# A change to a kernel

A Trainium2 kernel in raw Bass. Each change is traced through the code before it is run; then its result is given, and at the end why.

## The inputs

From the reference program:

~~~python
kernel_name = 'mk_gnn_preln_d1_gnn_r8_6732b0'
~~~

The reference program's inputs, by name, type and shape:

~~~text
x: float32 [12500, 256]
src: int32 [212500]
dst: int32 [212500]
edge_attr_128: float32 [212500, 128]
node_vec1: float32 [12500, 1]
node_vec1_n2: float32 [12500, 1]
L0_gnn_z_in: float32 [512, 256]
L0_gnn_z_out: float32 [512, 256]
L0_gnn_W_cent: float32 [1, 256]
L0_gnn_b_cent: float32 [256]
L0_gnn_W_vor: float32 [1, 256]
L0_gnn_b_vor: float32 [256]
L0_gnn_W_sum: float32 [128, 256]
L0_gnn_b_sum: float32 [256]
~~~

## The kernel

This version passes the check below. Parts that the changes do not touch are left out, as marked.

~~~python
from contextlib import ExitStack
import concourse.bass as bass
from concourse import mybir
ALU = mybir.AluOpType
AXIS = mybir.AxisListType
ACT = mybir.ActivationFunctionType
F32 = mybir.dt.float32
BF16 = mybir.dt.bfloat16
F16 = mybir.dt.float16
I32 = mybir.dt.int32
P = 128
TABLES = 0
QUAD = 4
LOAD_TILES = 5
EDGE_SLOTS = 6
NODE_P = 125
WIDE_P = 112
STORE_WINDOWS = 6
X_WINDOWS = 5
HEAD = 100
EPS = 1e-5
SEGMENT_QUADS = (25, 175, 130, 86)
ROW_GROUPS = (2, 2, 2, 2)
SORT_WINDOWS = 100
PIECE_SLOTS = 11
# ... lines 26 to 53 stand in the diff
    E, F = edge.shape
    DEG = z_in.shape[0]
    KZ = DEG // P
    FULL = E // P
    REST = E - FULL * P
    NT = FULL + (REST > 0)
    NQ = -(-NT // QUAD)
    NW = N // NODE_P
    SW = SORT_WINDOWS
    LOC = NODE_P
    ROW, SUM, KEY = F + 2, F + 1, F + 1
    NTP = NQ * QUAD
    NLOAD = FULL // LOAD_TILES
    assert N == NW * NODE_P and NODE_P <= P and NW <= P and F == P and NW == SW
    assert NT % QUAD == 1 and REST > 0 and FULL % LOAD_TILES == 0 and DEG % P == 0
    assert NW % X_WINDOWS == 0 and DEG <= 2048 and sum(SEGMENT_QUADS) == NQ and SW * QUAD <= 512
    NS = len(SEGMENT_QUADS)
    quad0 = [sum(SEGMENT_QUADS[:s]) for s in range(NS + 1)]
    def segment_of(q):
        return max(s for s in range(NS) if quad0[s] <= q)
    edges_in = [(quad0[s + 1] - quad0[s]) * QUAD * P if s + 1 < NS else E - quad0[s] * QUAD * P for s in range(NS)]
    assert max(edges_in) + P < MARK and all(q * QUAD % LOAD_TILES == 0 for q in quad0[:NS])
    rows_in = [P * g for g in ROW_GROUPS]
    GMAX = max(ROW_GROUPS)
    pieces = [-(-(edges_in[s] // rows_in[s] + SW) // STAGE) * STAGE for s in range(NS)]
    piece0 = [sum(pieces[:s]) for s in range(NS + 1)]
    CMAX = max(pieces)
# ... lines 81 to 86 stand in the diff
        return sum(1 for c in range(min(n, FULL)) if c // LOAD_TILES % EDGE_SLOTS == slot)
    key_chunks = [(0, 0, HEAD), (0, HEAD, NTP // 2), (0, NTP // 2, NT), (1, 0, NTP // 2), (1, NTP // 2, NT)]
    KEYS = len(key_chunks)
    SRC_KEYS = 3
    assert HEAD >= SEGMENT_QUADS[0] * QUAD
    side = [[] for _ in range(NQ)]
    LAG = INDEX_RING + 2
    todo = {"totals": [(segment_of(h), ("totals", h, 0)) for h in range(quad0[1], NQ)],
# ... lines 95 to 100 stand in the diff
    backlog = [0.0, 0.0, 0.0]
    def cost(item):
        return COST[f"piece{ROW_GROUPS[item[1]]}" if item[0] == "piece" else item[0]]
    def put(q, item):
        side[q].append(item)
        for e in range(3):
            backlog[e] += cost(item)[e]
    put(0, ("lists", 0, 0))
    for i in range(1, SRC_KEYS):
        put(i - 1, ("keys", i, 0))
    for i in range(SRC_KEYS, KEYS):
        put(quad0[1] + i - SRC_KEYS, ("keys", i, 0))
    for s in range(1, NS):
        put(quad0[s] - 4, ("starts", s, 0))
        put(quad0[s] - 3, ("lists", s, 0))
    backlog = [0.0, 0.0, 0.0]
    for q in range(2, NQ):
        s = segment_of(q)
        for e in range(3):
            backlog[e] = max(0.0, backlog[e] + BASE[e] - BUDGET)
        left = [x for x in todo["totals"] if x[0] == s + 1]
        if left and q >= quad0[s] + 1:
            for _ in range(min(-(-len(left) // max(1, quad0[s + 1] - 5 - q)), len(left))):
# ... lines 124 to 131 stand in the diff
            while q >= KEYS1 and todo[line] and not (line == "node" and todo["stats"]):
                item = todo[line][0][1]
                kind = item[0]
                if max(backlog[e] + min(COST[kind][e], BUDGET) for e in range(3)) > BUDGET + BACKLOG:
                    break
# ... lines 137 to 144 stand in the diff
            return ctx.enter_context(nc.sbuf_tensor(name, shape, dt))
        def sem(name):
            return ctx.enter_context(nc.semaphore(name))
        base = sb("base", [P, NW, D])
        work = base[:, :, :].rearrange("p a b -> p (a b)")
# ... lines 150 to 164 stand in the diff
        hot_t = sb("hot_t", [P, COUNT_RING, 2, SW, 2], BF16)
        ident = sb("ident", [P, P])
        before_b = sb("before_b", [P, P], BF16)
        after_b = sb("after_b", [P, P], BF16)
        unmark_b = sb("unmark_b", [P, P], BF16)
        ones_b = sb("ones_b", [P, P], BF16)
        ones_f = sb("ones_f", [P, 1])
# ... lines 172 to 175 left out
        iota_h = sb("iota_h", [P, LOC, 2], BF16)
        iota_c = sb("iota_c", [P, CMAX], F16)
        junk = sb("junk", [P, QUAD, SW], BF16)
        pos_f = sb("pos_f", [P, 4, QUAD])
        pos_i = sb("pos_i", [P, INDEX_RING, QUAD], I32)
        counts = sb("counts", [P, max(SW * QUAD, CMAX)])
        upto = sb("upto", [P, max(SW * QUAD, CMAX)])
        start_of = sb("start_of", [P, 2, SW * QUAD])
        lists = sb("lists", [P, 5, SW])
        n_int = sb("n_int", [P, 2, SW], I32)
        cols = sb("cols", [P, 2])
        row_f = counts[:, 0:CMAX]
        step = upto[:, 0:CMAX]
# ... lines 189 to 195 stand in the diff
        sumT = sb("sumT", [P, 2, LOC])
        vec_cols = sb("vec_cols", [P, 2, NW])
        rows_b = sb("rows_b", [P, 5, D])
        w_sb = sb("w_sb", [P, D])
        stats = sb("stats", [P, 2, 6])
        meanvar = sb("meanvar", [P, NW, 2])
        rstd = sb("rstd", [P, 3, NW])
# ... lines 203 to 208 stand in the diff
        ps_rank = bank[0][:, 0:SW * QUAD]
        ps_total = bank[1]
        ps_piece = [bank[2], bank[3], bank[5]]
        iota_ps = bank[4][:, 0:LOC]
        ps_in_count = bank[6][0:LOC, 0:NW]
        ps_sumT = bank[0:2]
        ps_y = bank[6:8]
        s_src_in = sem("s_src_in")
        s_dst_in = sem("s_dst_in")
        s_const_in = sem("s_const_in")
        s_fill_out = sem("s_fill_out")
        s_edge = [sem(f"s_edge{i}") for i in range(EDGE_SLOTS)]
        s_edge_last = sem("s_edge_last")
        s_x = [sem(f"s_x{i}") for i in range(NW // X_WINDOWS)]
        s_scatter = [sem(f"s_scatter{i}") for i in range(EDGE_SLOTS)]
        s_scatter_last = sem("s_scatter_last")
# ... lines 225 to 232 stand in the diff
        s_keys = sem("s_keys")
        s_chain = sem("s_chain")
        s_hot_t = sem("s_hot_t")
        s_snap = sem("s_snap")
        s_sumT = sem("s_sumT")
        s_sumT_sb = sem("s_sumT_sb")
        s_total = sem("s_total")
# ... lines 240 to 246 left out
        s_lists = sem("s_lists")
# ... lines 248 to 252 left out
        s_row_key = sem("s_row_key")
        s_hot_n = sem("s_hot_n")
        s_piece = sem("s_piece")
# ... lines 256 to 263 left out
        s_out_deg = sem("s_out_deg")
        s_bias = sem("s_bias")
# ... lines 266 to 268 left out
        s_node = sem("s_node")
        s_y = sem("s_y")
        s_added = sem("s_added")
        def by_partition(ap):
            return ap.rearrange("(p w) d -> p w d", w=NW)
        def wait_scattered(eng, n):
            for slot in range(EDGE_SLOTS):
                if scattered(slot, n):
                    eng.wait_ge(s_scatter[slot], 16 * scattered(slot, n))
            if n > FULL:
                eng.wait_ge(s_scatter_last, 16)
        def wait_sums(eng, n):
            stores = -(-n // STAGE)
# ... lines 282 to 311 stand in the diff
            sp.dma_start(src_i[:, 0:FULL], src[0:FULL * P].rearrange("(p t) -> p t", p=P)).then_inc(s_src_in, 16)
            def load_edges(g):
                if g >= EDGE_SLOTS:
                    sp.wait_ge(s_scatter[g % EDGE_SLOTS], 16 * LOAD_TILES * (g // EDGE_SLOTS))
                sp.dma_start(edge_ring[:, g % EDGE_SLOTS, :, 0:F],
                             edge[0:FULL * P, :].rearrange("(p t) f -> p t f", p=P)[
                                 :, g * LOAD_TILES:(g + 1) * LOAD_TILES, :]).then_inc(s_edge[g % EDGE_SLOTS], 16)
            load_edges(0)
            sp.dma_start(dst_i[:, 0:FULL], dst[0:FULL * P].rearrange("(p t) -> p t", p=P)).then_inc(s_dst_in, 16)
            for g in range(1, EDGE_SLOTS):
                load_edges(g)
            sp.wait_ge(s_cleared, 1)
            sp.dma_start(edge_last[0:REST, 0:F], edge[FULL * P:E, :]).then_inc(s_edge_last, 16)
            for s in range(NS):
                sp.dma_start(area[s][edges_in[s]:edges_in[s] + rows_in[s], :].rearrange("(p k) f -> p (k f)", p=P),
                             fill[:, 0:ROW_GROUPS[s] * ROW]).then_inc(s_fill_out, 16)
            for k, v in enumerate((cent, vor)):
                sp.dma_start(vec_cols[0:NODE_P, k, :], v.rearrange("(p w) o -> p (w o)", w=NW)).then_inc(s_const_in, 16)
            for k, v in enumerate((w_cent, w_vor, b_cent, b_vor, b_sum)):
                row = v if k < 2 else v.rearrange("(o d) -> o d", o=1)
                sp.dma_start(rows_b[:, k, :], row[0].partition_broadcast(P)).then_inc(s_const_in, 16)
            sp.dma_start(w_sb[:, :], w_sum).then_inc(s_const_in, 16)
            def x_windows(i):
# ... lines 335 to 340 stand in the diff
                    if -(-(g - EDGE_SLOTS + 1) * LOAD_TILES // QUAD) + LOAD_AHEAD == q:
                        load_edges(g)
                if X0 <= q < X0 + 2 * len(s_x) and (q - X0) % 2 == 0:
# ... lines 344 to 358 stand in the diff
                    sp.dma_start(by_partition(out)[p0:p1, w0:w1, :], base[p0:p1, w0:w1, :]).then_inc(s_out, 16)
            sp.wait_ge(s_out, 16 * 2 * (len(store_start) - 1))
        @block.gpsimd
        def _(pool):
            g = nc.gpsimd
            g.iota(pid[:, :], pattern=[[0, 1]], base=0, channel_multiplier=1,
                   allow_small_or_imprecise_dtypes=True).then_inc(s_made, 1)
            g.iota(iota_n[:, :], pattern=[[1, P]], base=0, channel_multiplier=0,
                   allow_small_or_imprecise_dtypes=True).then_inc(s_made, 1)
            g.iota(iota_h[:, :, :], pattern=[[1, LOC], [0, 2]], base=0, channel_multiplier=0,
                   allow_small_or_imprecise_dtypes=True).then_inc(s_made, 1)
            g.iota(iota_c[:, :], pattern=[[1, CMAX]], base=0, channel_multiplier=0,
                   allow_small_or_imprecise_dtypes=True).then_inc(s_made, 1)
            for q in range(NQ):
                pool.wait_ge(s_index, q + 1)
                for t in tiles(q):
                    c = q * QUAD + t
                    index = pos_i[:, q % INDEX_RING, t:t + 1]
                    rows = area[segment_of(q)][:, :]
                    if c < FULL:
                        load, slot, at = c // LOAD_TILES, c // LOAD_TILES % EDGE_SLOTS, c % LOAD_TILES
                        if at == 0:
                            pool.wait_ge(s_row_key, load + 1)
                        g.indirect_dma_start(rows, bass.IndirectOffsetOnAxis(index, 0), edge_ring[:, slot, at, :],
                                             None).then_inc(s_scatter[slot], 16)
                    else:
# ... lines 385 to 404 stand in the diff
            chained = [0]
            def mark(ins):
                chained[0] += 1
                ins.then_inc(s_chain, 1)
                return chained[0]
            def need(count):
                dve.wait_ge(s_chain, count)
            def link(ins):
                need(mark(ins))
            link(v.memset(fill, -1.0))
            v.memset(src_i[:, FULL:NT], 0)
            v.memset(dst_i[:, FULL:NT], 0)
            v.memset(edge_ring[:, :, :, F:SUM], 1.0)
            v.memset(edge_last[:, F:SUM], 1.0)
            v.memset(dst_parts[:, :, NT:NTP], -1.0)
            v.memset(src_w[:, NT:NTP], -1.0)
            v.memset(key_f[:, NT:NTP], 0.0)
            v.memset(mark_col[:, :], -MARK)
            v.memset(ones_b[:, :], 1.0).then_inc(s_cleared, 1)
            link(v.memset(ones_f[:, :], 1.0))
# ... lines 425 to 465 left out
            def totals(h):
                if h >= COUNT_RING:
                    dve.wait_ge(s_total, h - COUNT_RING + 1)
                hot_tiles(hot_t[:, h % COUNT_RING, :, :, :], src_w, h, SW).then_inc(s_hot_t, 1)
            def by_window(ap):
                return ap.rearrange("p (g w t) -> p w g t", g=2, t=2)
            def starts(s):
                dve.wait_ge(s_total, quad0[s + 1])
                if s >= 2:
                    dve.wait_ge(s_rank, quad0[s - 1] + 1)
                many = counts[:, 0:SW * QUAD]
                v.tensor_copy(many.rearrange("p (w g t) -> p w g t", g=2, t=2),
                              by_window(ps_total[:, 0:SW * QUAD])).then_inc(s_snap, 1)
                dve.wait_ge(s_snap, s + 1)
                link(v.tensor_tensor_scan(upto[:, 0:SW * QUAD], ones_f[:, 0:1].to_broadcast([P, SW * QUAD]),
                                           many, 0.0, ALU.mult, ALU.add))
                v.tensor_tensor(start_of[:, s % 2, :], upto[:, 0:SW * QUAD], many, ALU.subtract).then_inc(s_starts, 1)
                dve.wait_ge(s_starts, s + 1)
            def make_lists(s):
                b = s % 2
                C = pieces[s]
                first = start_of[:, b, :].rearrange("p (w t) -> p w t", t=QUAD)[:, :, 0]
                many, ends, begins, origin, change = (lists[:, i, :] for i in range(5))
                v.tensor_scalar(n_int[:, 0, SW - 1:SW], first[:, SW - 1:SW], -1.0, edges_in[s] + rows_in[s] - 1.0,
                                ALU.mult, ALU.add)
                link(v.scalar_tensor_tensor(out=n_int[:, 0, 0:SW - 1], in0=first[:, 1:SW], scalar=rows_in[s] - 1.0,
                                            in1=first[:, 0:SW - 1], op0=ALU.add, op1=ALU.subtract))
                link(v.tensor_scalar(n_int[:, 1, :], n_int[:, 0, :], -rows_in[s], None, ALU.bitwise_and))
                link(v.tensor_scalar(many, n_int[:, 1, :], 1.0 / rows_in[s], 1.0, ALU.mult, ALU.max))
                link(v.tensor_tensor_scan(ends, ones_f[:, 0:1].to_broadcast([P, SW]), many, 0.0, ALU.mult, ALU.add))
                link(v.tensor_tensor(begins, ends, many, ALU.subtract))
# ... lines 497 to 504 stand in the diff
                v.tensor_scalar(step[0:SW, 0:C], iota_c[0:SW, 0:C], cols[0:SW, 0:1], None, ALU.is_ge).then_inc(s_step, 1)
                dve.wait_ge(s_first_row, s + 1)
                link(v.scalar_tensor_tensor(out=row_f[:, 0:C], in0=iota_c[:, 0:C], scalar=float(rows_in[s]),
                                            in1=ps_total[:, 0:C], op0=ALU.mult, op1=ALU.add))
                if s >= 2:
                    dve.wait_ge(s_staged, piece0[s - 1])
                at = slice(32 * b, 32 * b + 1)
                v.tensor_scalar(row_i[at, 0:C], row_f[at, 0:C], float(edges_in[s]), None, ALU.min).then_inc(s_first_taken, 1)
                dve.wait_ge(s_window_of, s + 1)
                v.memset(same[:, b, 0:1], 0.0)
                link(v.tensor_scalar(wkey[:, b, 0:C], ps_total[:, 0:C], -1.0, 256.0, ALU.add, ALU.mult))
                v.tensor_tensor(same[:, b, 1:C], wkey[:, b, 1:C], wkey[:, b, 0:C - 1], ALU.is_equal).then_inc(s_lists, 1)
                dve.wait_ge(s_lists, s + 1)
            def piece(s, c):
                n = piece0[s] + c
                if c == 0:
                    dve.wait_ge(s_lists, s + 1)
                dve.wait_ge(s_piece_in[n % PIECE_SLOTS], 16 * (n // PIECE_SLOTS + 1))
                if n >= HOT_SLOTS:
                    dve.wait_ge(s_piece, n - HOT_SLOTS + 1)
                G = ROW_GROUPS[s]
                v.scalar_tensor_tensor(out=hot_n[:, n % HOT_SLOTS, 0:G, :],
# ... lines 527 to 529 left out
                                       op0=ALU.add, op1=ALU.is_equal).then_inc(s_hot_n, 1)
# ... lines 531 to 535 left out
            def fold(s, c):
# ... lines 537 to 540 left out
                dve.wait_ge(s_piece, n + 1)
# ... lines 542 to 544 left out
                else:
                    dve.wait_ge(s_staged, n)
                    v.scalar_tensor_tensor(out=to, in0=stage[0:LOC, (n - 1) // STAGE % STAGES, (n - 1) % STAGE, :],
                                           scalar=same[0:LOC, s % 2, c:c + 1], in1=new,
                                           op0=ALU.mult, op1=ALU.add).then_inc(s_staged, 1)
            def hist(h):
# ... lines 551 to 554 left out
                hot_tiles(hot_dh[:, b, :, :, :], dst_parts[:, 0, :], h, LOC).then_inc(s_hot, 1)
            def indegrees():
                dve.wait_ge(s_count, NQ)
                v.tensor_scalar(deg_i[0:LOC, :], ps_in_count, DEG - 1.0, None, ALU.min).then_inc(s_in_deg, 1)
            def stat(w):
# ... lines 560 to 564 left out
                v.bn_aggr(meanvar[0:NODE_P, w, :], stats[0:NODE_P, w % 2, :]).then_inc(s_mean, 1)
                if w == NW - 1:
                    dve.wait_ge(s_mean, NW)
                    v.tensor_scalar(rstd[0:NODE_P, 0, :], meanvar[0:NODE_P, :, 1], EPS, None, ALU.add).then_inc(s_var, 1)
            def degrees():
                dve.wait_ge(s_root, 1)
                link(v.reciprocal(rstd[0:NODE_P, 2, :], rstd[0:NODE_P, 1, :]))
                v.scalar_tensor_tensor(out=shift[0:NODE_P, :], in0=meanvar[0:NODE_P, :, 0], scalar=-1.0,
                                       in1=rstd[0:NODE_P, 2, :], op0=ALU.mult, op1=ALU.mult).then_inc(s_deg, 1)
                dve.wait_ge(s_const_in, 16 * 8)
            def node_args(w):
                b = w % 2
                if w >= 2:
                    dve.wait_ge(s_node, w - 1)
                for k in range(2):
                    last = v.scalar_tensor_tensor(out=gate[0:NODE_P, b, k * D:(k + 1) * D], in0=rows_b[0:NODE_P, k, :],
                                                  scalar=vec_cols[0:NODE_P, k, w:w + 1], in1=rows_b[0:NODE_P, 2 + k, :],
                                                  op0=ALU.mult, op1=ALU.add)
                    if k == 0:
                        yield
                last.then_inc(s_pre, 1)
                yield
            def node_sum(w):
                b = w % 2
                acc = base[0:NODE_P, w, :]
                dve.wait_ge(s_norm, w + 1)
                m = mark(v.tensor_tensor(acc, acc, normed[0:NODE_P, b, :], ALU.add))
                dve.wait_ge(s_gate, w + 1)
                yield
                need(m)
                m = mark(v.tensor_tensor(acc, acc, gate[0:NODE_P, b, 0:D], ALU.add))
                yield
                need(m)
                v.tensor_tensor(acc, acc, gate[0:NODE_P, b, D:2 * D], ALU.add).then_inc(s_node, 1)
                yield
            def node(w):
# ... lines 601 to 620 stand in the diff
                if q >= HOT_RING:
                    dve.wait_ge(s_based, q - HOT_RING + 1)
                hot_tiles(hot_w[:, q % HOT_RING, :, :, :], src_w, q, SW).then_inc(s_hot_w, 1)
            def index(q):
                dve.wait_ge(s_pos, q + 1)
                if q >= INDEX_RING:
                    c0 = (q - INDEX_RING) * QUAD
                    for load in sorted({c // LOAD_TILES for c in range(c0, c0 + QUAD)}):
                        dve.wait_ge(s_scatter[load % EDGE_SLOTS], 16 * LOAD_TILES * (load // EDGE_SLOTS + 1))
                v.tensor_copy(pos_i[:, q % INDEX_RING, :], pos_f[:, q % 4, :]).then_inc(s_index, 1)
            keys(0)
            dve.wait_ge(s_made, 3)
            for h in range(quad0[1]):
                totals(h)
# ... lines 635 to 637 left out
            for q in range(NQ):
                if q + 1 < NQ:
                    hot_rows(q + 1)
                for what, s, i in side[q] + (after if q == NQ - 1 else []):
                    if what == "keys":
                        keys(s)
                    elif what == "totals":
                        totals(s)
                    elif what == "starts":
                        starts(s)
                    elif what == "lists":
                        make_lists(s)
                    elif what == "hist":
                        hist(s)
                    elif what == "stats":
                        stat(s)
                    elif what == "degrees":
                        degrees()
                    elif what == "node":
                        node(s)
                    elif what == "indegrees":
                        indegrees()
                    elif what == "piece":
                        piece(s, i)
                index(q)
            ahead = pieces[NS - 1] - SW
            dve.wait_ge(s_node, NW)
# ... lines 665 to 670 stand in the diff
                    add_product(c - ahead - ADD_LAG)
        @block.scalar
        def _(act):
            a = nc.scalar
            act.wait_ge(s_cleared, 1)
            act.dma_start(src_i[0:REST, FULL:NT], src[FULL * P:E].rearrange("(p t) -> p t", t=1)).then_inc(s_src_in, 16)
            act.dma_start(dst_i[0:REST, FULL:NT], dst[FULL * P:E].rearrange("(p t) -> p t", t=1)).then_inc(s_dst_in, 16)
            def positions(q):
# ... lines 679 to 683 left out
                for t in range(QUAD):
                    last = a.activation(junk[:, t, :], part[:, t // 2, :, t % 2], ACT.Relu, bias=mark_col[:, :],
                                        accum_out=pos_f[:, q % 4, t:t + 1])
                last.then_inc(s_pos, 1)
            def row_keys(g):
                act.wait_ge(s_keys, 1 if (g + 1) * LOAD_TILES <= HEAD else SRC_KEYS)
                act.wait_ge(s_edge[g % EDGE_SLOTS], 16 * (g // EDGE_SLOTS + 1))
                a.activation(edge_ring[:, g % EDGE_SLOTS, :, KEY], key_f[:, g * LOAD_TILES:(g + 1) * LOAD_TILES],
                             ACT.Copy).then_inc(s_row_key, 1)
            def store_sums(n):
                n0 = n - n % STAGE
                act.wait_ge(s_staged, n0 + STAGE)
                b = n // STAGE % STAGES
                act.dma_start(sums[:, n0:n0 + STAGE, :], stage[0:LOC, b, :, :]).then_inc(s_sum_out[b], 16)
            def piece(s, c):
                n = piece0[s] + c
                if n % STAGE == 0 and c >= 2 * STAGE:
                    store_sums(n - 2 * STAGE)
# ... lines 702 to 707 stand in the diff
                    act.wait_ge(s_y, n - 1)
                a.activation(sumT[:, n % 2, :], ps_sumT[n % 2][:, 0:LOC], ACT.Copy).then_inc(s_sumT_sb, 1)
            row_keys(0)
            row_keys(1)
            for q in range(NQ):
                positions(q)
                for g in range(2, NLOAD):
                    if max(0, -(-g * LOAD_TILES // QUAD) - 1) == q:
                        row_keys(g)
                if q == NQ - 2:
                    act.wait_ge(s_edge_last, 16)
                    a.activation(edge_last[:, KEY:ROW], key_f[:, FULL:NT], ACT.Copy).then_inc(s_row_key, 1)
                for what, s, i in side[q] + (after if q == NQ - 1 else []):
                    if what == "degrees":
                        act.wait_ge(s_var, 1)
                        a.activation(rstd[0:NODE_P, 1, :], rstd[0:NODE_P, 0, :], ACT.Sqrt).then_inc(s_root, 1)
                    elif what == "node" and s < NW:
                        b, w = s % 2, s
                        if s == 0:
                            act.wait_ge(s_deg, 1)
                        if s >= 2:
                            act.wait_ge(s_node, s - 1)
                        a.activation(normed[0:NODE_P, b, :], base[0:NODE_P, w, :], ACT.Relu, bias=shift[0:NODE_P, w:w + 1],
# ... lines 731 to 748 stand in the diff
        def _(pe):
            t_ = nc.tensor
            def add_totals(h, hot):
                s = segment_of(h)
                if h == quad0[s] and s > 0:
                    pe.wait_ge(s_lists, s)
                    pe.wait_ge(s_snap, s)
                return t_.matmul(ps_total[:, 0:SW * QUAD], ones_b[:, :], hot.rearrange("p g w t -> p (g w t)"),
                                 start=(h == quad0[s]), stop=(h == quad0[s + 1] - 1))
            def totals(h):
                pe.wait_ge(s_hot_t, h + 1)
                add_totals(h, hot_t[:, h % COUNT_RING, :, :, :]).then_inc(s_total, 1)
            def make_lists(s):
                C = pieces[s]
                pe.wait_ge(s_list_row, s + 1)
                pe.wait_ge(s_snap, s + 1)
                t_.matmul(ps_total[0:SW, 0:1], lists[0:1, 2, :], ones_f[0:1, 0:1], start=True, stop=True)
                t_.matmul(ps_total[0:SW, 1:2], lists[0:1, 4, :], ones_f[0:1, 0:1], start=True,
# ... lines 767 to 773 left out
            def rank(q):
# ... lines 775 to 781 left out
                t_.matmul(ps_rank, before_b[:, :], hot, start=False, stop=True,
                          skip_group_check=True).then_inc(s_rank, 1)
            def rebase(q):
                pe.wait_ge(s_pos, q + 1)
                hot = hot_w[:, q % HOT_RING, :, :, :].rearrange("p g w t -> p (g w t)")
                t_.matmul(ps_rank, after_b[:, :], hot, start=False, stop=False, skip_group_check=True)
                t_.matmul(ps_rank, unmark_b[:, :], hot, start=False, stop=True, skip_group_check=True).then_inc(s_based, 1)
            def piece(s, c):
                n = piece0[s] + c
# ... lines 791 to 793 left out
                to = ps_piece[n % PIECE_BANKS][0:LOC, 0:SUM]
                for k in range(ROW_GROUPS[s]):
                    last = t_.matmul(to, hot_n[:, n % HOT_SLOTS, k, :], piece_ring[:, n % PIECE_SLOTS, k, 0:SUM], start=(k == 0),
                                     stop=(k == ROW_GROUPS[s] - 1))
                last.then_inc(s_piece, 1)
            def add_tables(w):
                if w == 0:
# ... lines 801 to 810 stand in the diff
                    pe.wait_ge(s_in_deg, 1)
                pe.wait_ge(s_sumT_sb, n + 1)
                if n >= 2:
                    pe.wait_ge(s_added, n - 1)
                t_.matmul(ps_y[n % 2][0:NODE_P, 0:D], sumT[:, n % 2, :], w_sb[:, :], start=True, stop=True).then_inc(s_y, 1)
            def count(h):
                b = h % COUNT_RING
                pe.wait_ge(s_hot, h + 1)
                for t in tiles(h):
                    last = t_.matmul(ps_in_count, hot_dh[:, b, t // 2, :, t % 2], hot_dl[:, b, t // 2, :, t % 2],
                                     start=(h == 0 and t == 0), stop=(h == NQ - 1 and t == len(tiles(h)) - 1))
                last.then_inc(s_count, 1)
            for h in range(quad0[1]):
                totals(h)
            for q in range(NQ):
                rank(q)
                for what, s, i in side[q] + (after if q == NQ - 1 else []):
                    if what == "totals":
                        totals(s)
                    elif what == "lists":
# ... lines 831 to 836 left out
            ahead = pieces[NS - 1] - SW
# ... lines 838 to 846 left out
def kernel(**inputs):
# ... lines 848 to 860 left out
    tables = [nc.dram_tensor(f"table{t}", (n // NODE_P * P, f), _mybir.dt.float32).ap() for t in range(TABLES)]
# ... lines 862 to 866 left out
~~~

## The check

Each version is built for the chip and then run in the instruction-level simulator with its race detector on. The run must end, and the outputs must be finite and agree with the reference within bounds. A version can fail by a data race, a semaphore race, a deadlock, NaN or inf, wrong values, a read of memory that it has not written, or a refusal by the build. The simulator fills memory that was never written with NaN and refuses most reads of bytes that still belong to an earlier tile.

## Change 1, to the kernel above

~~~diff
--- before.py
+++ after.py
@@ -26,28 +26,32 @@
 HOT_SLOTS = 6
 STAGE = 2
 STAGES = 6
-AHEAD = 10
-TABLE_SLOTS = 6
+PIECE_AHEAD = 3
+ROWS_LOADED = 4
+TABLE_SLOTS = 8
+EARLY = 2
+EARLY_WINDOWS = 3
 FOLD_LAG = 2
 PIECE_BANKS = 3
 GATHERS = 6
-Z_GROUP = 10
-INDEX_RING = 12
+INDEX_RING = 8
 HOT_RING = 3
 COUNT_RING = 3
 LOAD_AHEAD = 4
 MARK = 2.0 ** 18
+Z_LAG = 20
+EARLY_LAG = 5
 LOAD_LAG = 10
 COUNT_LAG = LOAD_LAG + 4
 SUM_LAG = COUNT_LAG
 PRODUCT_LAG = SUM_LAG + 2
 ADD_LAG = PRODUCT_LAG + 2
-BUDGET = 5.0
+BUDGET = 5.1
 BACKLOG = 2.0
 BASE = (0.55, 1.2, 2.5)
 COST = {"keys": (8.0, 0.0, 0.0), "totals": (0.36, 0.4, 0.0), "starts": (2.0, 0.0, 0.0), "lists": (8.0, 2.0, 0.0),
         "hist": (0.8, 0.8, 0.0), "stats": (0.62, 0.0, 0.0), "degrees": (2.0, 0.0, 0.0), "indegrees": (0.3, 0.0, 0.0),
-        "node": (2.3, 0.0, 1.3), "piece2": (0.83, 0.75, 0.3)}
+        "early": (0.0, 0.0, 3.5), "node": (2.3, 0.0, 1.3), "piece2": (0.83, 0.75, 0.3)}
 def gnn_kernel(nc, x, src, dst, edge, cent, vor, z_in, z_out, w_cent, b_cent, w_vor, b_vor, w_sum, b_sum,
                tables, out):
     N, D = x.shape
@@ -81,6 +85,7 @@
     assert CMAX <= 512
     area = [nc.dram_tensor(f"sorted{s}", (edges_in[s] + rows_in[s], ROW), F32).ap() for s in range(NS)]
     sums = nc.dram_tensor("sums", (NODE_P, piece0[NS], SUM), F32).ap()
+    early_sums = nc.dram_tensor("early_sums", (NODE_P, SW, EARLY, SUM), F32).ap()
     def tiles(q):
         return range(min(QUAD, NT - q * QUAD))
     def scattered(slot, n):
@@ -95,6 +100,7 @@
             "piece": [(s, ("piece", s, c)) for s in range(NS - 1) for c in range(pieces[s])],
             "hist": [(0, ("hist", n, 0)) for n in range(NQ)] + [(0, ("indegrees", 0, 0))],
             "node": [(0, ("degrees", 0, 0))] + [(0, ("node", w, 0)) for w in range(NW + 1)],
+            "early": [(s + 2, ("early", s, w)) for s in range(EARLY) for w in range(0, SW, ROWS_LOADED)],
             "stats": [(0, ("stats", w, 0)) for w in range(NW)]}
     KEYS1 = quad0[1] + KEYS - SRC_KEYS
     STATS0 = quad0[1] + 50
@@ -124,8 +130,13 @@
                 put(q, todo["totals"].pop(0)[1])
         left = [x for x in todo["piece"] if x[0] < s]
         if q >= quad0[s] + LAG and left:
-            for _ in range(min(-(-len(left) // max(1, quad0[s + 1] - 4 - q)), len(left))):
+            for _ in range(min(-(-len(left) // max(1, quad0[s + 1] - 3 - q)), len(left))):
                 put(q, todo["piece"].pop(0)[1])
+        left = [x for x in todo["early"] if x[0] == s]
+        if left and q >= quad0[s]:
+            every = max(1, (quad0[s + 1] - 2 - quad0[s]) // (SW // ROWS_LOADED))
+            if (q - quad0[s]) % every == 0 or q >= quad0[s + 1] - 2:
+                put(q, todo["early"].pop(0)[1])
         if q >= STATS0 and todo["stats"]:
             put(q, todo["stats"].pop(0)[1])
         for line in ("node", "hist"):
@@ -137,8 +148,11 @@
                 put(q, todo[line].pop(0)[1])
                 if kind in ("node", "degrees"):
                     break
-    assert not todo["totals"] and not todo["stats"]
+    assert not todo["totals"] and not todo["stats"] and not todo["early"]
     after = [x[1] for kind in ("piece", "hist", "node") for x in todo[kind]]
+    side_ahead = [side[q] for q in range(PIECE_AHEAD, NQ)]
+    side_ahead = [sum(side[0:PIECE_AHEAD + 1], [])] + side_ahead[1:] + [after] + [[] for _ in range(PIECE_AHEAD - 1)]
+    assert len(side_ahead) == NQ
     store_start = list(range(0, SW, STORE_WINDOWS)) + [SW]
     with ExitStack() as ctx:
         def sb(name, shape, dt=F32):
@@ -150,15 +164,21 @@
         src_i = work[:, 0:NT].bitcast(I32)
         dst_i = work[:, NTP:NTP + NT].bitcast(I32)
         edge_ring = sb("edge_ring", [P, EDGE_SLOTS, LOAD_TILES, ROW])
-        table_ring = edge_ring[:, :, :, :].rearrange("p a b f -> p (a b f)")[:, 0:TABLE_SLOTS * NS * SUM].rearrange(
-            "p (a s n) -> p a s n", s=NS, n=SUM)
-        assert TABLE_SLOTS * NS * SUM <= EDGE_SLOTS * LOAD_TILES * ROW
+        LATE = NS - EARLY
+        table_ring = edge_ring[:, :, :, :].rearrange("p a b f -> p (a b f)")[:, 0:TABLE_SLOTS * LATE * SUM].rearrange(
+            "p (a s n) -> p a s n", s=LATE, n=SUM)
+        assert TABLE_SLOTS * LATE * SUM <= EDGE_SLOTS * LOAD_TILES * ROW
         edge_last = sb("edge_last", [P, ROW])
         key_f = sb("key_f", [P, NTP])
+        EW = EARLY_WINDOWS
+        early_ring = key_f[:, 0:2 * EW * EARLY * SUM].rearrange("p (b w s n) -> p b w s n", b=2, s=EARLY, n=SUM)
+        early_start = list(range(0, SW, EW)) + [SW]
         src_w = sb("src_w", [P, NTP], BF16)
         hot_dh = sb("hot_dh", [P, COUNT_RING, 2, LOC, 2], BF16)
         hot_dl = sb("hot_dl", [P, COUNT_RING, 2, NW, 2], BF16)
         dst_parts = sb("dst_parts", [P, 2, NTP], BF16)
+        z_rows = dst_parts[:, :, :].rearrange("p k t -> p (k t)").bitcast(F32)[:, 0:GATHERS * D].rearrange(
+            "p (a n) -> p a n", n=D)
         gate = sb("gate", [P, 2, 2 * D])
         normed = sb("normed", [P, 2, D])
         hot_w = sb("hot_w", [P, HOT_RING, 2, SW, 2], BF16)
@@ -189,7 +209,7 @@
         row_i = sb("row_i", [P, CMAX], I32)
         wkey = sb("wkey", [P, 2, CMAX])
         same = sb("same", [P, 2, CMAX])
-        last_i = sb("last_i", [P, SW, NS], I32)
+        last_i = sb("last_i", [P, NS, SW], I32)
         piece_ring = sb("piece_ring", [P, PIECE_SLOTS, GMAX, ROW])
         hot_n = sb("hot_n", [P, HOT_SLOTS, GMAX, LOC])
         stage = sb("stage", [P, STAGES, STAGE, SUM])
@@ -203,6 +223,7 @@
         shift = sb("shift", [P, NW])
         deg_i = sb("deg_i", [P, NW], I32)
         out_count = sb("out_count", [P, NW])
+        early_count = sb("early_count", [P, NW])
         out_i = sb("out_i", [P, NW], I32)
         fill = piece_ring[:, 0, :, :].rearrange("p k f -> p (k f)")
         bank = [ctx.enter_context(nc.psum_tensor(f"bank{i}", [P, 512], F32)) for i in range(8)]
@@ -225,8 +246,10 @@
         s_piece_in = [sem(f"s_piece_in{i}") for i in range(PIECE_SLOTS)]
         s_sum_out = [sem(f"s_sum_out{i}") for i in range(STAGES)]
         s_table_in = [sem(f"s_table_in{i}") for i in range(TABLE_SLOTS)]
-        s_z_in = [sem(f"s_z_in{i}") for i in range(NW // Z_GROUP)]
-        s_z_out = [sem(f"s_z_out{i}") for i in range(GATHERS)]
+        s_early_out = sem("s_early_out")
+        s_early_in = [sem(f"s_early_in{i}") for i in range(2)]
+        s_z_row = [sem(f"s_z_row{i}") for i in range(GATHERS)]
+        s_z_in_added = sem("s_z_in_added")
         s_out = sem("s_out")
         s_made = sem("s_made")
         s_cleared = sem("s_cleared")
@@ -282,30 +305,43 @@
             for b in range(STAGES):
                 if (stores + STAGES - 1 - b) // STAGES:
                     eng.wait_ge(s_sum_out[b], 16 * ((stores + STAGES - 1 - b) // STAGES))
-        def load_tables(eng, w, segments):
-            if w == 0:
-                wait_scattered(eng, NT)
-            if w >= TABLE_SLOTS:
-                eng.wait_ge(s_sumT, w - TABLE_SLOTS + 1)
-                eng.wait_ge(s_out_deg, w - TABLE_SLOTS + 1)
-            wait_sums(eng, piece0[NS - 1] + edges_in[NS - 1] // rows_in[NS - 1] + w + 1)
-            for s in segments:
-                at = eng.value_load(last_i[0:1, w, s:s + 1], min_val=0, max_val=piece0[NS] - 1)
-                eng.dma_start(table_ring[0:NODE_P, w % TABLE_SLOTS, s, :],
-                              sums[:, bass.ds(at, 1), :].rearrange("p o f -> p (o f)")
-                              ).then_inc(s_table_in[w % TABLE_SLOTS], 16)
-        def load_piece(eng, s, c):
-            n = piece0[s] + c
-            if c == 0 or s == NS - 1 and c == 1:
-                eng.wait_ge(s_fill_out, 16 * NS)
-                wait_scattered(eng, min(quad0[s + 1] * QUAD, NT))
-                eng.wait_ge(s_lists, s + 1)
-            if n >= PIECE_SLOTS:
-                eng.wait_ge(s_piece, n - PIECE_SLOTS + 1)
-            row = eng.value_load(row_i[32 * (s % 2):32 * (s % 2) + 1, c:c + 1], min_val=0, max_val=edges_in[s])
-            eng.dma_start(piece_ring[:, n % PIECE_SLOTS, 0:ROW_GROUPS[s], :].rearrange("p k f -> p (k f)"),
-                         area[s][bass.ds(row, rows_in[s]), :].rearrange("(p k) f -> p (k f)", k=ROW_GROUPS[s])
-                         ).then_inc(s_piece_in[n % PIECE_SLOTS], 16)
+        def loaded(engine, ap, top):
+            return nc.values_load_multi_w_load_instructions(ap, engines=[engine], min_val=0, max_val=top)[1]
+        class Rows:
+            def __init__(self, eng, engine, s):
+                self.eng, self.engine, self.s, self.values = eng, engine, s, []
+            def load(self, c):
+                eng, s = self.eng, self.s
+                n = piece0[s] + c
+                if c == 0:
+                    eng.wait_ge(s_fill_out, 16 * NS)
+                    wait_scattered(eng, min(quad0[s + 1] * QUAD, NT))
+                    eng.wait_ge(s_lists, s + 1)
+                if c % ROWS_LOADED == 0:
+                    self.values = loaded(self.engine, row_i[32 * (s % 2):32 * (s % 2) + 1,
+                                                            c:min(c + ROWS_LOADED, pieces[s])], edges_in[s])
+                if n >= PIECE_SLOTS:
+                    eng.wait_ge(s_piece, n - PIECE_SLOTS + 1)
+                row = self.values[c % ROWS_LOADED]
+                eng.dma_start(piece_ring[:, n % PIECE_SLOTS, 0:ROW_GROUPS[s], :].rearrange("p k f -> p (k f)"),
+                              area[s][bass.ds(row, rows_in[s]), :].rearrange("(p k) f -> p (k f)", k=ROW_GROUPS[s])
+                              ).then_inc(s_piece_in[n % PIECE_SLOTS], 16)
+        class Tables:
+            def __init__(self, eng, engine, s):
+                self.eng, self.engine, self.s, self.values = eng, engine, s, []
+            def load(self, w):
+                eng, s, slot = self.eng, self.s, w % TABLE_SLOTS
+                if w == 0:
+                    wait_scattered(eng, NT)
+                if w % ROWS_LOADED == 0:
+                    self.values = loaded(self.engine, last_i[0:1, s, w:w + ROWS_LOADED], piece0[NS] - 1)
+                if w >= TABLE_SLOTS:
+                    eng.wait_ge(s_sumT, w - TABLE_SLOTS + 1)
+                    eng.wait_ge(s_out_deg, w - TABLE_SLOTS + 1)
+                wait_sums(eng, piece0[s] + edges_in[s] // rows_in[s] + w + 1)
+                at = self.values[w % ROWS_LOADED]
+                eng.dma_start(table_ring[0:NODE_P, slot, s - EARLY, :],
+                              sums[:, bass.ds(at, 1), :].rearrange("p o f -> p (o f)")).then_inc(s_table_in[slot], 16)
         block = ctx.enter_context(nc.Block())
         @block.sync
         def _(sp):
@@ -335,6 +371,16 @@
                 w0, w1 = i * X_WINDOWS, (i + 1) * X_WINDOWS
                 for p0, p1 in ((0, WIDE_P), (WIDE_P, NODE_P)):
                     sp.dma_start(base[p0:p1, w0:w1, :], by_partition(x)[p0:p1, w0:w1, :]).then_inc(s_x[i], 16)
+            def load_early(g):
+                w0, w1 = early_start[g:g + 2]
+                if g >= 2:
+                    sp.wait_ge(s_sumT, early_start[g - 1])
+                    sp.wait_ge(s_out_deg, early_start[g - 1])
+                sp.dma_start(early_ring[0:NODE_P, g % 2, 0:w1 - w0, :, :].rearrange("p w s n -> p (w s n)"),
+                             early_sums[:, w0:w1, :, :].rearrange("p w s n -> p (w s n)")
+                             ).then_inc(s_early_in[g % 2], 16)
+            rows = [Rows(sp, mybir.EngineType.SP, s) for s in range(NS)]
+            tables = Tables(sp, mybir.EngineType.SP, EARLY)
             X0 = quad0[1] + 4
             for q in range(NQ):
                 for g in range(EDGE_SLOTS, NLOAD):
@@ -344,15 +390,19 @@
                     if q == X0:
                         sp.wait_ge(s_keys, KEYS)
                     x_windows((q - X0) // 2)
-                for what, s, i in side[q] + (after if q == NQ - 1 else []):
+                for what, s, i in side_ahead[q]:
                     if what == "piece":
-                        load_piece(sp, s, i)
+                        rows[s].load(i)
+            sp.wait_ge(s_row_key, NLOAD + 1)
+            sp.wait_ge(s_early_out, 16 * EARLY * SW)
             ahead = pieces[NS - 1] - SW
             for c in range(pieces[NS - 1] + LOAD_LAG):
-                if c < pieces[NS - 1] and c % 2 == 0:
-                    load_piece(sp, NS - 1, c)
+                if c < pieces[NS - 1]:
+                    rows[NS - 1].load(c)
+                if c >= ahead + EARLY_LAG and c - ahead - EARLY_LAG in early_start[:-1]:
+                    load_early(early_start.index(c - ahead - EARLY_LAG))
                 if c >= ahead + LOAD_LAG:
-                    load_tables(sp, c - ahead - LOAD_LAG, range(NS // 2))
+                    tables.load(c - ahead - LOAD_LAG)
             for w0, w1 in zip(store_start, store_start[1:]):
                 sp.wait_ge(s_added, w1)
                 for p0, p1 in ((0, WIDE_P), (WIDE_P, NODE_P)):
@@ -385,20 +435,21 @@
                         pool.wait_ge(s_row_key, NLOAD + 1)
                         g.indirect_dma_start(rows, bass.IndirectOffsetOnAxis(index[0:REST, :], 0),
                                              edge_last[0:REST, :], None).then_inc(s_scatter_last, 16)
-            def gather(w, table, index, done):
-                g.indirect_dma_start(base[0:NODE_P, w, :], None, table[:, :],
-                                     bass.IndirectOffsetOnAxis(index[0:NODE_P, w:w + 1], 0),
-                                     compute_op=ALU.add).then_inc(done, 16)
-            pool.wait_ge(s_node, NW)
+            def gather(n, table, index):
+                w = n % NW
+                if n >= GATHERS:
+                    pool.wait_ge(s_z_in_added, min(n - GATHERS + 1, NW))
+                if n >= NW + GATHERS:
+                    pool.wait_ge(s_added, n - NW - GATHERS + 1)
+                g.indirect_dma_start(z_rows[0:NODE_P, n % GATHERS, :], None, table[:, :],
+                                     bass.IndirectOffsetOnAxis(index[0:NODE_P, w:w + 1], 0)
+                                     ).then_inc(s_z_row[n % GATHERS], 16)
             pool.wait_ge(s_in_deg, 1)
             for w in range(NW):
-                gather(w, z_in, deg_i, s_z_in[w // Z_GROUP])
+                gather(w, z_in, deg_i)
             for w in range(NW):
                 pool.wait_ge(s_out_deg, w + 1)
-                pool.wait_ge(s_bias, w + 1)
-                if w >= GATHERS:
-                    pool.wait_ge(s_added, w - GATHERS + 1)
-                gather(w, z_out, out_i, s_z_out[w % GATHERS])
+                gather(NW + w, z_out, out_i)
         @block.vector
         def _(dve):
             v = nc.vector
@@ -497,8 +548,8 @@
                 link(v.scalar_tensor_tensor(out=origin, in0=begins, scalar=-float(rows_in[s]), in1=first,
                                             op0=ALU.mult, op1=ALU.add))
                 v.tensor_copy(change[:, 0:1], origin[:, 0:1])
-                v.tensor_scalar(last_i[:, 0:SW - 1, s], ends[:, 0:SW - 1], piece0[s] - 1.0, None, ALU.add)
-                v.memset(last_i[:, SW - 1:SW, s], piece0[s] + C - 1)
+                v.tensor_scalar(last_i[:, s, 0:SW - 1], ends[:, 0:SW - 1], piece0[s] - 1.0, None, ALU.add)
+                v.memset(last_i[:, s, SW - 1:SW], piece0[s] + C - 1)
                 v.tensor_tensor(change[:, 1:SW], origin[:, 1:SW], origin[:, 0:SW - 1], ALU.subtract).then_inc(s_list_row, 1)
                 dve.wait_ge(s_list_col, s + 1)
                 link(v.tensor_copy(cols[0:SW, :], ps_total[0:SW, 0:2]))
@@ -601,20 +652,30 @@
                 works = ([node_args(w)] if w < NW else []) + ([node_sum(w - 1)] if w > 0 else [])
                 while works:
                     works = [x for x in works if next(x, "done") != "done"]
+            def add_z(n):
+                acc = base[0:NODE_P, n % NW, :]
+                dve.wait_ge(s_z_row[n % GATHERS], 16 * (n // GATHERS + 1))
+                return v.tensor_tensor(acc, z_rows[0:NODE_P, n % GATHERS, :], acc, ALU.add)
             def count_out(w):
-                dve.wait_ge(s_table_in[w % TABLE_SLOTS], 16 * NS * (w // TABLE_SLOTS + 1))
-                link(v.tensor_reduce(out_count[0:NODE_P, w:w + 1], table_ring[0:NODE_P, w % TABLE_SLOTS, :, F],
-                                     AXIS.X, ALU.add))
+                g = w // EW
+                if w % EW == 0:
+                    dve.wait_ge(s_early_in[g % 2], 16 * (g // 2 + 1))
+                dve.wait_ge(s_table_in[w % TABLE_SLOTS], 16 * LATE * (w // TABLE_SLOTS + 1))
+                early, late = early_ring[0:NODE_P, g % 2, w % EW, :, :], table_ring[0:NODE_P, w % TABLE_SLOTS, :, :]
+                link(v.tensor_reduce(early_count[0:NODE_P, w:w + 1], early[:, :, F], AXIS.X, ALU.add))
+                link(v.scalar_tensor_tensor(out=out_count[0:NODE_P, w:w + 1], in0=late[:, 0, F:SUM],
+                                            scalar=early_count[0:NODE_P, w:w + 1], in1=late[:, 1, F:SUM],
+                                            op0=ALU.add, op1=ALU.add))
                 v.tensor_scalar(out_i[0:NODE_P, w:w + 1], out_count[0:NODE_P, w:w + 1], DEG - 1.0, None,
                                 ALU.min).then_inc(s_out_deg, 1)
-                if w % Z_GROUP == 0:
-                    dve.wait_ge(s_z_in[w // Z_GROUP], 16 * Z_GROUP)
                 acc = base[0:NODE_P, w, :]
+                dve.wait_ge(s_z_in_added, w + 1)
                 v.scalar_tensor_tensor(out=acc, in0=rows_b[0:NODE_P, 4, :], scalar=out_count[0:NODE_P, w:w + 1], in1=acc,
                                        op0=ALU.mult, op1=ALU.add).then_inc(s_bias, 1)
             def add_product(w):
+                dve.wait_ge(s_bias, w + 1)
+                link(add_z(NW + w))
                 dve.wait_ge(s_y, w + 1)
-                dve.wait_ge(s_z_out[w % GATHERS], 16 * (w // GATHERS + 1))
                 v.tensor_tensor(base[0:NODE_P, w, :], ps_y[w % 2][0:NODE_P, 0:D], base[0:NODE_P, w, :],
                                 ALU.add).then_inc(s_added, 1)
             def hot_rows(q):
@@ -665,6 +726,8 @@
             for c in range(pieces[NS - 1] + ADD_LAG):
                 if c < pieces[NS - 1]:
                     piece(NS - 1, c)
+                if Z_LAG <= c < NW + Z_LAG:
+                    add_z(c - Z_LAG).then_inc(s_z_in_added, 1)
                 if ahead + COUNT_LAG <= c < pieces[NS - 1] + COUNT_LAG:
                     count_out(c - ahead - COUNT_LAG)
                 if c >= ahead + ADD_LAG:
@@ -702,6 +765,12 @@
                 if c == pieces[s] - 1:
                     store_sums(n - STAGE)
                     store_sums(n)
+            def copy_early(s, w0):
+                wait_sums(act, piece0[s + 1])
+                for w, at in enumerate(loaded(mybir.EngineType.Activation, last_i[0:1, s, w0:w0 + ROWS_LOADED],
+                                              piece0[NS] - 1), w0):
+                    act.dma_start(early_sums[:, w, s, :], sums[:, bass.ds(at, 1), :].rearrange("p o f -> p (o f)")
+                                  ).then_inc(s_early_out, 16)
             def copy_sum(n):
                 act.wait_ge(s_sumT, n + 1)
                 if n >= 2:
@@ -731,18 +800,17 @@
                                      scale=rstd[0:NODE_P, 2, w:w + 1]).then_inc(s_norm, 1)
                         act.wait_ge(s_pre, s + 1)
                         a.activation(gate[0:NODE_P, b, :], gate[0:NODE_P, b, :], ACT.Sigmoid).then_inc(s_gate, 1)
+                    elif what == "early":
+                        copy_early(s, i)
                     elif what == "piece":
                         piece(s, i)
             ahead = pieces[NS - 1] - SW
-            for c in range(1, AHEAD, 2):
-                load_piece(act, NS - 1, c)
+            tables = Tables(act, mybir.EngineType.Activation, NS - 1)
             for c in range(pieces[NS - 1] + SUM_LAG + 1):
-                if c + AHEAD < pieces[NS - 1] and (c + AHEAD) % 2 == 1:
-                    load_piece(act, NS - 1, c + AHEAD)
                 if c < pieces[NS - 1]:
                     piece(NS - 1, c)
                 if ahead + LOAD_LAG <= c < pieces[NS - 1] + LOAD_LAG:
-                    load_tables(act, c - ahead - LOAD_LAG, range(NS // 2, NS))
+                    tables.load(c - ahead - LOAD_LAG)
                 if c >= ahead + SUM_LAG + 1:
                     copy_sum(c - ahead - SUM_LAG - 1)
         @block.tensor
@@ -801,10 +869,14 @@
                     pe.wait_ge(s_lists, NS)
                 if w >= 2:
                     pe.wait_ge(s_sumT_sb, w - 1)
-                pe.wait_ge(s_table_in[w % TABLE_SLOTS], 16 * NS * (w // TABLE_SLOTS + 1))
+                g = w // EW
+                pe.wait_ge(s_early_in[g % 2], 16 * (g // 2 + 1))
+                pe.wait_ge(s_table_in[w % TABLE_SLOTS], 16 * LATE * (w // TABLE_SLOTS + 1))
                 for k in range(NS):
-                    last = t_.matmul(ps_sumT[w % 2][:, 0:LOC], table_ring[0:NODE_P, w % TABLE_SLOTS, k, 0:F],
-                                     ident[0:NODE_P, 0:LOC], start=(k == 0), stop=(k == NS - 1))
+                    table = (early_ring[0:NODE_P, g % 2, w % EW, k, 0:F] if k < EARLY
+                             else table_ring[0:NODE_P, w % TABLE_SLOTS, k - EARLY, 0:F])
+                    last = t_.matmul(ps_sumT[w % 2][:, 0:LOC], table, ident[0:NODE_P, 0:LOC],
+                                     start=(k == 0), stop=(k == NS - 1))
                 last.then_inc(s_sumT, 1)
             def product(n):
                 if n == 0:
~~~

### Trace

1. The hunks, in order.
- Constants: PIECE_AHEAD 3, ROWS_LOADED 4, TABLE_SLOTS 8, EARLY 2, EARLY_WINDOWS 3, INDEX_RING 8, Z_LAG 20, EARLY_LAG 5; AHEAD and Z_GROUP go.
- Scheduling: DRAM `early_sums`, a todo line "early", and `side_ahead`.
- Buffers: `table_ring` narrows to LATE = 2 segments; `early_ring` aliases `key_f`; `z_rows` aliases `dst_parts`; `last_i` becomes [P, NS, SW]; `early_count` is new.
- Semaphores: s_early_out, s_early_in[2], s_z_row[6], s_z_in_added replace s_z_in and s_z_out.
- Helpers: classes Rows and Tables, which load registers four at a time.
- SP: `load_early`, all piece loads, and the tables of segment 2.
- Pool: plain gathers into `z_rows`.
- DVE: `last_i` indexing, `add_z`, and new `count_out` and `add_product`.
- ACT: `copy_early`, and the tables of segment 3.
- PE: `add_tables` reads both rings.

2. Sizes. SEGMENT_QUADS sums to 416, so NQ = 416, NTP = 1664 and NT = 1661 (NT % 4 == 1). With F = 128, SUM = 129. `early_ring` takes 2*3*2*129 = 1548 fp32 columns of key_f's 1664. `z_rows` takes 6*D; with x [12500, 256] D is 256, so 1536 of 2*1664 bf16 = 1664 fp32. Both views fit. `table_ring` is 8*2*129 = 2064 of 6*5*130 = 3900.

3. Is `side_ahead` the right length? The slice has 413 entries; the first is replaced by the sum of side[0..3], leaving 413; [after] and two empties make 416. Entry q is side[q+3] from q = 1 on, so the assertion holds.

4. Are all early items placed? Segment 2: (330-2-200)//25 = 5, at q = 200, 205, ..., 320, which is 25 puts. Segment 3: (416-2-330)//25 = 3, at 330, ..., 402, also 25. `assert ... not todo["early"]` is met. At q = 200 the segment 0 pieces ended by q = 196 (`quad0[s + 1] - 3 - q`), and `wait_sums(act, piece0[s + 1])` closes the copy's read of `sums`.

5. Does SP running three quads ahead block itself? In segment 3 the 360 pieces of segment 2 begin at q = 340, about ceil(360/73) = 5 a quad. SP at q loads side[q+3]; the last of those waits for the piece eleven before, which lies in side[q+1]. DVE there needs index(q), whose scatters belong to loads SP issued about nine quads earlier. ACT's row_keys at q needs edges that SP issued at about q-1. Nothing there needs SP beyond q, so this place closes.

6. Aliases over time. `sp.wait_ge(s_row_key, NLOAD + 1)` stands before any write to early_ring, covering ACT's reads of key_f. Pool's first z gather follows `pool.wait_ge(s_in_deg, 1)`, which DVE raises only after s_count reaches NQ, hence after all hist work on dst_parts. Both are closed by those lines.

7. z ring. gather(n) waits s_z_in_added for n-5, capped at 100; gather(106) reuses the slot of n = 100 and waits s_added >= 1, raised after `link(add_z(NW + w))`. Slot 106 % 6 = 4 = 100 % 6. Each s_z_row has one DMA in flight. `count_out` waits s_z_in_added w+1 before touching acc. This is in order.

8. The last phase on SP. For each c the order is: `rows[NS - 1].load(c)`, then `load_early` when c - ahead - 5 is in early_start, then `tables.load(c - ahead - LOAD_LAG)` with LOAD_LAG = 10. early_start is 0, 3, 6, 9, ....
- c = ahead+5: load_early(0), no wait.
- c = ahead+8: load_early(1), no wait.
- c = ahead+10: tables.load(0).
- c = ahead+11: rows.load, then load_early(2), since 11 - 5 = 6 is index 2. After that would come tables.load(1).

9. Can load_early(2) get past its waits? With g = 2 it runs `sp.wait_ge(s_sumT, early_start[g - 1])` and the same on s_out_deg, so both must reach 3: windows 0, 1 and 2 must be consumed. The slot logic itself is right, since g = 0 held windows 0..2.

10. Who raises s_out_deg to 3? Only `count_out`, one per window. count_out(1) waits `s_table_in[w % TABLE_SLOTS], 16 * LATE * (w // TABLE_SLOTS + 1)`: s_table_in[1] >= 32. Two DMAs feed that semaphore: 16 from ACT's Tables for segment 3 and 16 from SP's Tables for segment EARLY. SP's share for window 1 is issued by tables.load(1), which stands after load_early(2) in the same iteration c = ahead+11; window 2's follows at ahead+12. SP is stopped before both. s_table_in[1] stays at 16, so s_out_deg stays at 1.

11. Does PE escape? s_sumT comes from `add_tables`, which waits the same s_table_in[1] >= 32. s_sumT stays at 1 as well, so SP's first wait, s_sumT >= 3, is never met.

12. Could another engine supply the missing load? ACT builds `Tables(act, ..., NS - 1)`, segment 3 only, and SP's instructions are in one program. An independent second loop: count_out(2) sits at DVE c = ahead+16, after piece(ahead+16), which waits s_piece_in from SP's loads up to ahead+16, while SP has loaded only through ahead+11. EARLY_LAG 5 against LOAD_LAG 10 puts the third early load ahead of the tables it depends on.

13. Does the trip occur? `ahead` = pieces[3] - 100. Segment 3 has 85*512 + REST = 43520 + REST edges, so pieces[3] is 270 and ahead 170; SP reaches c = 181 of a loop to 280. The PE lines of this phase are left out, but the deciding waits in add_tables and count_out are printed.

14. Remaining places. `tables.load` with TABLE_SLOTS 8 waits s_sumT w-7, reached at PE's c = ahead+6+w, below SP's ahead+10+w, so that lag alone would be sound. The last_i writes and reads agree on [s, w]. In `count_out` the scalar is a [125, 1] SBUF column and the inputs are SBUF, starting at partition 0, so no quadrants differ.

15. Weighing: the hang is fixed by program order, on every schedule. No earlier race, space excess or unwritten read was found in the printed lines. Forecast: SP should stop at load_early(2), PE and DVE at window 1, and the version should fail by deadlock.

Verdict before the run: it deadlocks (chance of passing: 3 in 100).

### Result

The version deadlocked.

~~~text
DeadlockException: Deadlock detected!
simulate(): machine quiescent with 5 timeline(s) still parked — deadlock:
  Core 0: DVE waits for SP, SP waits for PE, PE waits for DVE.
  Core 0: DVE is stuck at I-42339 (EventSemaphore, just before kernel.py:577): s_piece_in9 (Sem147) is 1648 and must be >= 1664. SP I-18302 (DMACopy, kernel.py:326) would add 16, but comes 8 instructions after I-18284, where SP is stuck; 7 more instructions would add to it.
  Core 0: SP is stuck at I-18284 (EventSemaphore, just before kernel.py:379): s_sumT (Sem180) is 0 and must be >= 3. PE I-65177 (Matmult, kernel.py:878) would add 1, but comes 13 instructions after I-65160, where PE is stuck; 99 more instructions would add to it.
  Core 0: PE is stuck at I-65160 (EventSemaphore, just before kernel.py:864): s_hot_n (Sem197) is 1142 and must be >= 1143. DVE I-42340 (TensorScalarPtr, kernel.py:577) would add 1, but comes 1 instruction after I-42339, where DVE is stuck; 87 more instructions would add to it.
  Core 0: PL is stuck at I-28050 (EventSemaphore, just before kernel.py:444): s_out_deg (Sem207) is 0 and must be >= 1. DVE I-42364 (TensorScalarPtr, kernel.py:669) would add 1, but comes 15 instructions after I-42339, where DVE is stuck; 99 more instructions would add to it.
  Core 0: ACT is stuck at I-53042 (DMACopy, kernel.py:760): s_staged (Sem199) is 1140 and must be >= 1142. DVE I-42344 (TensorScalarPtr, kernel.py:598) would add 1, but comes 3 instructions after I-42339, where DVE is stuck; 89 more instructions would add to it.
~~~

## Trying a fix

Step 12 found this loop. SP waits at `load_early(2)` for `s_sumT` 3; `s_piece_in9` 1648 of 1664 is piece 1142, c = ahead+12, SP's next load, where DVE parks, starving PE. `EARLY_LAG` must be at least 10 for the waits, at most 10 for `load_early(33)` inside the loop.

~~~diff
--- before.py
+++ after.py
@@ -41,5 +41,5 @@
 MARK = 2.0 ** 18
 Z_LAG = 20
-EARLY_LAG = 5
+EARLY_LAG = 10
 LOAD_LAG = 10
 COUNT_LAG = LOAD_LAG + 4
~~~

`load_early(g)` moves to c = ahead+10+3g, after the piece load of that iteration. Its newest needed window, 3g-4, is counted by DVE at that same c, with its tables issued four iterations earlier. The last early load falls at ahead+109, the loop's final iteration. The margin is zero on both sides, and PE's likely matching lag rests on left-out lines; a hidden race in the untested tail is the remaining risk. Chance of passing: 86 in 100.

The patched version passed the check.

The patched version passed, so the circular wait is gone and the simulator found no race in the tail; the chip was not tried. The patch cures the fault by order alone: every ring, load and wait of the change stays. It gives up lead: the first window of group g is counted four iterations after `load_early(g)`, not nine. The bound "at most 10" holds for the printed `range(pieces[NS - 1] + LOAD_LAG)`; a longer range would allow more only if `tables.load`, which has no upper bound of its own there, were also kept to windows below 100.

## Why change 1 failed

The rule: a queue may wait for a window's consumption only after it has issued everything that the consumers need from it up to that window. It follows from each engine's program order and from `COUNT_LAG = LOAD_LAG + 4`, which places `count_out(w)` behind `piece` at ahead+14+w. Before the change, `load_tables` at ahead+10+w waited only for window w-6, counted at ahead+8+w, whose row was already loaded.

The code sets this circular wait. A chip would hang too: the Trainium skill's page "Debugging Trainium Hangs" lists unsatisfiable semaphore waits as a cause.

The trace in hindsight. The forecast before the first run was right. Steps 8 and 9 decided it, and step 12 has the loop that the message reports.

Step 10 is false in "s_out_deg stays at 1", and step 11 in "s_sumT stays at 1": the message shows both at 0. Step 15's "PE and DVE at window 1" is false: both park on the piece of ahead+12, two iterations before window 0 is due at ahead+14. The missing table for window 1 is a real second block, but it is never reached.

Step 14's PE iteration rests on left-out PE lines; the pass of the patched version fits it without proving it. The message confirms step 13's 270 pieces: 960 + 270 = 1230 = 1142 + 1 + 87.

To carry over. When a load with a ring-reuse wait joins a queue that also issues the consumers' other inputs, compare the iteration where it waits with the one where the awaited window is consumed. Every load of that queue that the consumer needs up to then must already stand earlier in it. When the lag is raised, check that the last load still falls inside the loop.
